# A change to a kernel

A Trainium2 kernel in Tile for eight cores. Each change is traced through the code before it is run; then its result is given, and at the end why.

## The inputs

From the reference program:

~~~python
kernel_name = 'mk_adj_resnorm_d2_adj_r2_a3da42'
~~~

The reference program's inputs, by name, type and shape, before any split over the cores:

~~~text
x: bfloat16 [4096, 64]
adj: bfloat16 [4096, 4096]
L0_gnn_W_gat: bfloat16 [64, 64]
L0_gnn_a_gat: bfloat16 [128, 1]
L0_gnn_w_ih_e: bfloat16 [192, 128]
L0_gnn_w_hh_e: bfloat16 [192, 64]
L0_gnn_b_ih_e: bfloat16 [192]
L0_gnn_b_hh_e: bfloat16 [192]
L0_gnn_w_ih_n: bfloat16 [192, 64]
L0_gnn_w_hh_n: bfloat16 [192, 64]
L0_gnn_b_ih_n: bfloat16 [192]
L0_gnn_b_hh_n: bfloat16 [192]
L1_gnn_t: bfloat16 [1]
~~~

## The kernel

This version passes the check below.

~~~python
import contextlib
import concourse.bass as bass
from concourse import mybir
from concourse.masks import make_identity
BF = mybir.dt.bfloat16
F32 = mybir.dt.float32
ALU = mybir.AluOpType
ACT = mybir.ActivationFunctionType
NEG = 9000000000000000.0
EPS = 1e-5
NT = 4
GROUPS = [list(range(8))]
CHUNKS = {0: [(0, 8), (8, 16), (16, 24), (24, 32)], 1: [(0, 16), (16, 32)],
          2: [(0, 16), (16, 32)], 3: [(0, 16), (16, 24), (24, 32)]}
RELU_DVE = {(2, 1), (3, 0), (3, 1), (3, 2)}
def input_shard_spec():
    return {"adj": (("core_a", "core_b", "hbm"), None)}
class Op:
    def __init__(self, eng, dur, due, deps, fn, take=None, give=None):
        self.eng, self.dur, self.due, self.deps, self.fn = eng, dur, due, deps, fn
        self.take, self.give, self.start, self.end = take, give, None, None
class Graph:
    def __init__(self):
        self.ops = []
    def add(self, eng, dur, due, deps, fn, **kw):
        op = Op(eng, dur, due, [d for d in deps if d is not None], fn, **kw)
        self.ops.append(op)
        return op
    def landed(self, at):
        op = Op(None, 0, 0, [], None)
        op.start, op.end = at, at
        return op
    def order(self, slots):
        free, left, done = {}, list(self.ops), []
        while left:
            best = None
            for i, op in enumerate(left):
                if any(d.end is None for d in op.deps):
                    continue
                if op.take and slots[op.take] == 0:
                    continue
                at = free.get(op.eng, 0.0)
                for d in op.deps:
                    at = max(at, d.end + (0.0 if d.eng is None else 0.2 if d.eng == "PE" and op.eng != "PE" else 0.13))
                key = (at, op.due, i)
                if best is None or key < best[0]:
                    best = (key, i, at)
            _, i, at = best
            op = left.pop(i)
            op.start, op.end = at, at + op.dur
            free[op.eng] = op.end
            if op.take:
                slots[op.take] -= 1
            if op.give:
                slots[op.give] += 1
            done.append(op)
        return sorted(done, key=lambda o: o.start)
def kernel(tc, ins, outs):
    nc = tc.nc
    adj, x = ins["adj"], ins["x"]
    out = outs[0]
    E = mybir.EngineType
    with contextlib.ExitStack() as stack:
        cp = stack.enter_context(tc.sbuf_pool(name="const", bufs=1))
        bp = stack.enter_context(tc.psum_pool(name="bank", bufs=1))
        tp = stack.enter_context(tc.psum_pool(name="tr", bufs=2))
        stack.enter_context(tc.manual_schedule(engines={E.PE, E.DVE, E.Activation, E.SP, E.Pool}))
        def sb(name, shape, dt=F32):
            return cp.tile(shape, dt, name=name)
        aT = [sb(f"aT{t}", [128, 32, 128], BF) for t in range(NT)]
        xq = sb("xq", [128, 32, 66], BF)
        x_v = x[:, :].rearrange("(k p) f -> p k f", p=128)
        wieT = sb("wieT", [128, 1, 192], BF)
        for k0 in range(0, 32, 8):
            nc.scalar.dma_start(out=xq[:, k0:k0 + 8, 0:64], in_=x_v[:, k0:k0 + 8, :])
        for t in range(NT):
            for c, (k0, k1) in enumerate(CHUNKS[t]):
                nc.sync.dma_start_transpose(out=aT[t][:, k0:k1, :],
                                            in_=adj[128 * t:128 * (t + 1), 128 * k0:128 * k1])
                if (t, c) == (1, 0):
                    nc.sync.dma_start_transpose(out=wieT[:], in_=ins["L0_gnn_w_ih_e"][:, :])
        pid = nc.gpsimd.partition_id()
        db = sb("db", [128, 4], BF)
        nc.gpsimd.dma_start(out=db[:], in_=adj[:, :].flatten()[bass.ds(pid * 512, 512, 4097)]
                            .rearrange("(t p) -> p t", p=128))
        xo = sb("xo", [128, 4, 65], BF)
        nc.gpsimd.dma_start(out=xo[:, :, 0:64],
                            in_=x[bass.ds(pid * 512, 512), :].rearrange("(t p) f -> p t f", t=4))
        idb = sb("idb", [128, 128], BF)
        make_identity(nc, idb[:])
        wnat = sb("wnat", [96, 3, 2, 64], BF)
        for n, key in enumerate(("w_hh_e", "w_hh_n", "w_ih_n")):
            nc.gpsimd.dma_start(out=wnat[:, n], in_=ins["L0_gnn_" + key][:, :].rearrange("(c p) f -> p c f", p=96))
        wg = sb("wg", [64, 64], BF)
        av = sb("av", [64, 2], BF)
        nc.gpsimd.dma_start(out=wg[:], in_=ins["L0_gnn_W_gat"][:, :])
        nc.gpsimd.dma_start(out=av[:], in_=ins["L0_gnn_a_gat"][:, :].rearrange("(c p) o -> p (c o)", p=64))
        wh = sb("wh", [66, 512], BF)
        xT = sb("xT", [66, 4, 128], BF)
        nhalf = sb("nhalf", [128, 1])
        warm = sb("warm", [128, 128], BF)
        wgT = sb("wgT", [64, 65], BF)
        nc.vector.memset(warm[:], 0.0)
        nc.vector.memset(xq[:, :, 64:65], 1.0)
        nc.vector.memset(xo[:, :, 64:65], 1.0)
        nc.vector.memset(wh[:], 0.0)
        nc.vector.memset(xT[64:66, :, :], 1.0)
        nc.vector.memset(nhalf[:], -0.5)
        nc.vector.memset(wgT[:], 0.0)
        bias = {k: ins["L0_gnn_" + k][:].rearrange("(o f) -> o f", o=1)
                for k in ("b_ih_e", "b_hh_e", "b_ih_n", "b_hh_n")}
        nc.gpsimd.dma_start(out=wh[64:65, 0:192], in_=bias["b_ih_e"])
        nc.gpsimd.dma_start(out=wh[64:65, 192:384], in_=bias["b_ih_n"])
        nc.gpsimd.dma_start(out=wh[65:66, 0:128], in_=bias["b_hh_e"][:, 0:128])
        nc.gpsimd.dma_start(out=wh[65:66, 192:320], in_=bias["b_hh_n"][:, 0:128])
        nc.gpsimd.dma_start(out=wh[65:66, 384:448], in_=bias["b_hh_e"][:, 128:192])
        nc.gpsimd.dma_start(out=wh[65:66, 448:512], in_=bias["b_hh_n"][:, 128:192])
        tl = sb("tl", [128, 1])
        nc.scalar.activation(tl[:], nhalf[:], ACT.Tanh)
        B = [bp.tile([128, 512], F32, name=f"B{i}") for i in range(6)]
        for i in range(26):
            nc.tensor.matmul(B[5][:, 0:128], warm[:], warm[:], start=(i == 0), stop=(i == 25),
                             skip_group_check=True)
        g = Graph()
        V, S, P, G = "DVE", "ACT", "PE", "POOL"
        def dv(n, mode=1, ptr=0):
            return (66 + n / mode) / 960 + 0.061 * ptr
        def ac(n, psum=True):
            return (n + (60 if psum else 112)) / 1200
        def pe(n):
            return n / 1950 + 0.01
        l_d, l_x, l_w, l_b = (g.landed(v) for v in (12.0, 12.8, 15.0, 20.5))
        df = sb("df", [128, 4])
        dh = sb("dh", [128, 4])
        cf = sb("cf", [128, 4, 4])
        xcb = sb("xcb", [128, 4, 2, 65], BF)
        xcf = sb("xcf", [128, 4, 2, 64])
        idf = sb("idf", [128, 128])
        o_df = g.add(V, dv(4), 12, [l_d], lambda: nc.vector.tensor_copy(df[:], db[:]))
        o_c = [g.add(V, dv(4), 12, [l_d], fn) for fn in (
            lambda: nc.vector.tensor_scalar(cf[:, :, 0], db[:], 0.0, -1.0, ALU.is_gt, ALU.mult),
            lambda: nc.vector.tensor_scalar(cf[:, :, 1], db[:], 0.0, -1.0, ALU.is_lt, ALU.mult),
            lambda: nc.vector.tensor_scalar(cf[:, :, 2], db[:], -1.0, 0.0, ALU.mult, ALU.min),
            lambda: nc.vector.tensor_scalar(cf[:, :, 3], db[:], -1.0, None, ALU.mult),
        )]
        o_dh = g.add(V, dv(4), 28, [l_d], lambda: nc.vector.tensor_scalar(dh[:], db[:], 0.5, None, ALU.mult))
        o_idf = g.add(V, dv(128), 13, [], lambda: nc.vector.tensor_copy(idf[:], idb[:]))
        o_xcb = g.add(V, dv(520), 13, [l_x] + o_c, lambda: nc.vector.tensor_tensor(
            xcb[:], xo[:].unsqueeze(2).to_broadcast([128, 4, 2, 65]),
            cf[:, :, 0:2].unsqueeze(3).to_broadcast([128, 4, 2, 65]), ALU.mult))
        o_xcf = g.add(V, dv(512), 13, [l_x] + o_c, lambda: nc.vector.tensor_tensor(
            xcf[:], xo[:, :, 0:64].unsqueeze(2).to_broadcast([128, 4, 2, 64]),
            cf[:, :, 2:4].unsqueeze(3).to_broadcast([128, 4, 2, 64]), ALU.mult))
        winT = sb("winT", [64, 192], BF)
        wc = sb("wc", [64, 192], BF)
        uu = sb("uu", [128, 195])
        nab = sb("nab", [64, 2, 128], BF)
        pt = {}
        def tr(key, shape, dt=BF):
            pt[key] = tp.tile(shape, dt, name="tr")
            return pt[key]
        def f_w():
            pw = tr("w", [64, 3, 2, 96])
            for n in range(3):
                for c in range(2):
                    nc.tensor.transpose(pw[:, n, c, :], wnat[:, n, c, :], idb[0:96, 0:96])
        o_w = g.add(P, pe(576), 15, [l_w], f_w, take="tr")
        def pw3():
            return pt["w"][:].rearrange("p n c f -> p n (c f)")
        o_wh = [g.add(S, ac(256), 16, [o_w], lambda: nc.scalar.copy(
                    wh[0:64, 0:384].rearrange("p (n f) -> p n f", n=2)[:, :, 0:128], pw3()[:, 0:2, 0:128])),
                g.add(S, ac(128), 16, [o_w], lambda: nc.scalar.copy(
                    wh[0:64, 384:512].rearrange("p (n f) -> p n f", n=2), pw3()[:, 0:2, 128:192]))]
        o_winT = g.add(S, ac(192), 16, [o_w] + o_wh, lambda: nc.scalar.copy(winT[:], pw3()[:, 2, :]), give="tr")
        def f_x():
            px = tr("x", [64, 5, 128])
            for s in range(4):
                nc.tensor.transpose(px[:, s, :], xo[:, s, 0:64], idb[:])
            nc.tensor.transpose(px[:, 4, 0:64], wg[:], idb[0:64, 0:64])
        o_x = g.add(P, pe(576), 15, [l_x, l_w], f_x, take="tr")
        o_xT = g.add(S, ac(512), 16, [o_x], lambda: nc.scalar.copy(xT[0:64, :, :], pt["x"][:, 0:4, :]))
        o_wgT = g.add(S, ac(64), 16, [o_x, o_xT], lambda: nc.scalar.copy(wgT[:, 0:64], pt["x"][:, 4, 0:64]), give="tr")
        o_pc = g.add(P, pe(192), 17, [o_wgT, o_winT], lambda: nc.tensor.matmul(
            tr("c", [64, 192], F32)[:], wgT[:, 0:64], winT[:], start=True, stop=True), take="tr")
        o_wc = g.add(S, ac(192), 17, [o_pc], lambda: nc.scalar.copy(wc[:], pt["c"][:]), give="tr")
        o_nab = g.add(V, dv(256), 16, [l_w], lambda: nc.vector.tensor_scalar(
            nab[:], av[:].unsqueeze(2).to_broadcast([64, 2, 128]), -1.0, None, ALU.mult))
        def f_u():
            pu = tr("u", [128, 195], F32)
            for s in range(3):
                nc.tensor.matmul(pu[:, 65 * s:65 * (s + 1)], nab[:, s % 2, :], wgT[:], start=True, stop=True,
                                 skip_group_check=True)
        o_u = g.add(P, pe(195), 17, [o_wgT, o_nab], f_u, take="tr")
        o_uu = g.add(S, ac(195), 17, [o_u], lambda: nc.scalar.copy(uu[:], pt["u"][:]), give="tr")
        LO = (0, 65, 130, 194)
        WD = (65, 65, 64, 64)
        bank = {0: (0, 0, 0, 0), 1: (1, 1, 1, 1), 2: (2, 2, 2, 2), 3: (0, 0, 1, 4)}
        pgb = {0: 3, 1: 4, 2: 5, 3: 3}
        acc_free = {}
        def acc(t, f):
            return B[bank[t][f]][:, LO[f]:LO[f] + WD[f]]
        land = {}
        at = {0: (11.8, 14.3, 15.3, 16.3), 1: (18.3, 20.4), 2: (22.3, 24.3), 3: (26.3, 27.4, 28.6)}
        for t in range(NT):
            for c in range(len(CHUNKS[t])):
                land[t, c] = g.landed(at[t][c])
        x_land = [g.landed(v) for v in (12.0, 13.0, 13.7, 14.4)]
        clock = [12.5]
        fn = {}
        main = {}
        def masks(t, c):
            k0, k1 = CHUNKS[t][c]
            n = (k1 - k0) * 128
            for f, nm in enumerate(("mp", "mn", "rl")):
                fn[f, t, c] = sb(f"{nm}{t}_{c}", [128, k1 - k0, 128], BF)
            src = aT[t][:, k0:k1, :]
            due = clock[0] - 1.5
            fn["mp", t, c] = g.add(V, dv(n, 4), due, [land[t, c]], lambda: nc.vector.tensor_scalar(
                fn[0, t, c][:], src, 0.0, None, ALU.is_gt))
            fn["mn", t, c] = g.add(V, dv(n, 4), due, [land[t, c]], lambda: nc.vector.tensor_scalar(
                fn[1, t, c][:], src, 0.0, None, ALU.is_lt))
            if (t, c) in RELU_DVE:
                fn["rl", t, c] = g.add(V, dv(n, 4), due + 0.3, [land[t, c]], lambda: nc.vector.tensor_scalar(
                    fn[2, t, c][:], src, 0.0, None, ALU.max))
            else:
                fn["rl", t, c] = g.add(S, ac(n, False), due - 0.5, [land[t, c]], lambda: nc.scalar.activation(
                    fn[2, t, c][:], src, ACT.Relu))
        def products(t, c, f, first):
            k0, k1 = CHUNKS[t][c]
            dep = [land[t, c]] if f == 3 else [fn[("mp", "mn", "rl")[f], t, c]]
            for h in range(k0, k1, 8):
                def go(h=h):
                    for k in range(h, h + 8):
                        lhsT = aT[t][:, k, :] if f == 3 else fn[f, t, c][:, k - k0, :]
                        nc.tensor.matmul(acc(t, f), lhsT, xq[:, k, 0:WD[f]], start=False, stop=False,
                                         skip_group_check=True)
                main.setdefault((t, f), []).append(
                    g.add(P, pe(8 * WD[f]), clock[0], dep + [x_land[h // 8], first[f]], go))
                clock[0] += pe(8 * WD[f])
        def corrections(t, deps):
            w = (E.PE,)
            b = bank[t]
            def go_b():
                nc.tensor.matmul(B[b[0]][:, 0:130], idb[:], xcb[:, t].rearrange("p c f -> p (c f)"),
                                 start=True, stop=False, skip_group_check=True)
            pb = g.add(P, pe(130), clock[0], [o_xcb] + deps[b[0]], go_b)
            if b[2] == b[3]:
                def go_f():
                    nc.tensor.matmul(B[b[2]][:, 130:258], idf[:], xcf[:, t].rearrange("p c f -> p (c f)"),
                                     start=False, stop=False, skip_group_check=True)
                pf = g.add(P, pe(512), clock[0], [o_xcf, o_idf, pb], go_f)
                return [pb, pb, pf, pf]
            pr = []
            for f in (2, 3):
                def go_1(f=f):
                    nc.tensor.matmul(acc(t, f), idf[:], xcf[:, t, f - 2, :], start=True, stop=False,
                                     skip_group_check=True)
                pr.append(g.add(P, pe(256), clock[0], [o_xcf, o_idf] + deps[b[f]], go_1))
            return [pb, pb] + pr
        mine = sb("mine", [128, 4, 64], BF)
        every = sb("every", [128, 4, 8, 64], BF)
        def tail(t, end, readers):
            last = t == NT - 1
            w = {}
            def W(name, shape, dt=F32):
                w[name] = sb(f"{name}{t}", shape, dt)
                return w[name]
            pg = B[pgb[t]]
            pn = B[bank[t][0]][:, 0:130].rearrange("p (c f) -> p c f", c=2)
            accP = B[bank[t][0]][:, 0:130]
            cnt = pn[:, :, 64]
            x_t = xo[:, t, 0:64]
            A = {}
            def op(name, eng, dur, before, deps, fnc, **kw):
                A[name] = g.add(eng, dur, end - before, [A.get(d, None) if isinstance(d, str) else d for d in deps],
                                fnc, **kw)
            PN = main[t, 0] + main[t, 1]
            RA = main[t, 2] + main[t, 3]
            if not last:
                PN = PN + RA
            op("pgx", P, pe(512), 6.5, [o_xT, l_b, l_w] + o_wh + readers.get(pgb[t], []), lambda: nc.tensor.matmul(
                pg[:], xT[:, t, :], wh[:], start=True, stop=False, skip_group_check=True))
            s_b = W("s_b", [128, 2, 64], BF)
            op("s_b", S, ac(128), 6.5, PN, lambda: nc.scalar.copy(s_b[:], pn[:, :, 0:64]))
            sT = W("sT", [128, 128], BF)
            op("T1", P, pe(128), 6.2, ["s_b"], lambda: nc.tensor.transpose(
                tr(("s", t), [128, 128])[:], s_b[:].rearrange("p c f -> p (c f)"), idb[:]), take="tr")
            op("sT", S, ac(128), 6.0, ["T1"], lambda: nc.scalar.copy(sT[:], pt["s", t][:]), give="tr")
            op("gs", P, pe(192), 5.8, ["sT", "pgx"], lambda: nc.tensor.matmul(
                pg[:, 0:192], sT[:], wieT[:, 0, :], start=False, stop=False, skip_group_check=True))
            fe = W("fe", [128, 2])
            jk = [W(f"jk{c}_", [128, 130]) for c in range(2)]
            for c in range(2):
                op(f"f{c}", V, dv(130), 6.6, PN + [o_uu], lambda c=c: nc.vector.scalar_tensor_tensor(
                    jk[c][:], accP, 1.0, uu[:, 65 * c:65 * c + 130], ALU.mult, ALU.mult, accum_out=fe[:, c:c + 1]))
            ng, fl2, fk = W("ng", [128, 2]), W("fl2", [128, 2]), W("fk", [128, 2])
            op("ng", V, dv(2), 6.4, PN, lambda: nc.vector.tensor_scalar(ng[:], cnt, 0.0, NEG, ALU.is_le, ALU.mult))
            op("fl2", V, dv(2), 6.2, ["f0", "f1"], lambda: nc.vector.scalar_tensor_tensor(
                fl2[:], fe[:], 0.2, fe[:], ALU.mult, ALU.min))
            op("fk", V, dv(2), 6.0, ["fl2", "ng"], lambda: nc.vector.tensor_tensor(fk[:], fl2[:], ng[:], ALU.add))
            mx = W("mx", [128, 1])
            op("mx", V, dv(2), 5.8, ["fk"], lambda: nc.vector.scalar_tensor_tensor(
                mx[:], fk[:, 0:1], NEG, fk[:, 1:2], ALU.min, ALU.min))
            ex = W("ex", [128, 3])
            op("ex", S, ac(2), 5.6, ["mx"], lambda: nc.scalar.activation(
                ex[:, 1:3], fk[:], ACT.Exp, bias=mx[:], scale=-1.0))
            den, jk2, ri, ww = W("den", [128, 1]), W("jk2", [128, 2]), W("ri", [128, 1]), W("ww", [128, 3])
            op("den", V, dv(2), 5.3, ["ex"], lambda: nc.vector.scalar_tensor_tensor(
                jk2[:], cnt, 1.0, ex[:, 1:3], ALU.max, ALU.mult, accum_out=den[:]))
            op("exd", V, dv(2), 5.3, ["ex"], lambda: nc.vector.tensor_tensor(
                ex[:, 0:1], ex[:, 1:2], ex[:, 2:3], ALU.subtract))
            op("ri", V, dv(1), 5.1, ["den"], lambda: nc.vector.reciprocal(ri[:], den[:]))
            op("ww", V, dv(3, 1, 1), 4.9, ["ri", "exd"], lambda: nc.vector.tensor_scalar(
                ww[:], ex[:], ri[:], None, ALU.mult))
            g1, gb = W("g1", [128, 64]), W("gb", [128, 64], BF)
            op("g1", S, ac(64), 4.7, ["ww"] + main[t, 2], lambda: nc.scalar.activation(
                g1[:], acc(t, 2), ACT.Copy, scale=ww[:, 0:1]))
            op("gb", V, dv(64, 1, 1), 4.5, ["g1"] + main[t, 3], lambda: nc.vector.scalar_tensor_tensor(
                gb[:], acc(t, 3), ww[:, 2:3], g1[:], ALU.mult, ALU.add))
            gT = W("gT", [64, 128], BF)
            op("T2", P, pe(128), 4.2, ["gb"], lambda: nc.tensor.transpose(
                tr(("g", t), [64, 128])[:], gb[:], idb[:]), take="tr")
            op("gT", S, ac(128), 4.0, ["T2"], lambda: nc.scalar.copy(gT[:], pt["g", t][:]), give="tr")
            th, t1, npre, nn = (W(n, [128, 2, s]) for n, s in (("th", 128), ("t1", 64), ("npre", 64), ("nn", 64)))
            pg2 = pg[:, 0:384].rearrange("p (a f) -> p a f", a=2)
            pgh = pg[:, 384:512].rearrange("p (a f) -> p a f", a=2)
            dn, zd, s1 = (W(n, [128, 2, 64]) for n in ("dn", "zd", "s1"))
            y = W("y", [128, 64])
            def gru(a, b, sfx, deps, due):
                s, n = slice(a, b), b - a
                op("th" + sfx, S, ac(128 * n), due, deps, lambda: nc.scalar.activation(
                    th[:, s, :], pg2[:, s, 0:128], ACT.Tanh, scale=0.5))
                op("t1" + sfx, V, dv(64 * n), due - 0.4, ["th" + sfx], lambda: nc.vector.scalar_tensor_tensor(
                    t1[:, s, :], th[:, s, 0:64], 1.0, pgh[:, s, :], ALU.add, ALU.mult))
                op("np" + sfx, V, dv(64 * n), due - 0.7, ["t1" + sfx], lambda: nc.vector.scalar_tensor_tensor(
                    npre[:, s, :], t1[:, s, :], 0.5, pg2[:, s, 128:192], ALU.mult, ALU.add))
                op("nn" + sfx, S, ac(64 * n, False), due - 1.0, ["np" + sfx], lambda: nc.scalar.activation(
                    nn[:, s, :], npre[:, s, :], ACT.Tanh))
            def blend(a, b, sfx, due, pool=False):
                s, n = slice(a, b), b - a
                if pool:
                    op("dn" + sfx, G, 0.4, due, ["nn" + sfx, l_x], lambda: nc.gpsimd.tensor_tensor(
                        dn[:, s, :], x_t.unsqueeze(1).to_broadcast([128, n, 64]), nn[:, s, :], ALU.subtract))
                else:
                    op("dn" + sfx, V, dv(64 * n), due, ["nn" + sfx, l_x], lambda: nc.vector.tensor_tensor(
                        dn[:, s, :], x_t.unsqueeze(1).to_broadcast([128, n, 64]), nn[:, s, :], ALU.subtract))
                op("zd" + sfx, V, dv(64 * n), due - 0.3, ["dn" + sfx], lambda: nc.vector.scalar_tensor_tensor(
                    zd[:, s, :], th[:, s, 64:128], 1.0, dn[:, s, :], ALU.add, ALU.mult))
                op("s1" + sfx, V, dv(64 * n), due - 0.6, ["zd" + sfx], lambda: nc.vector.scalar_tensor_tensor(
                    s1[:, s, :], zd[:, s, :], 0.5, nn[:, s, :], ALU.mult, ALU.add))
            if not last:
                op("gg", P, pe(192), 3.7, ["gT", "gs", o_wc], lambda: nc.tensor.matmul(
                    pg[:, 192:384], gT[:], wc[:], start=False, stop=True, skip_group_check=True))
                gru(0, 2, "", ["gg"], 3.4)
                blend(0, 2, "", 2.2)
                s2 = W("s2", [128, 64])
                op("s2", V, dv(64), 1.4, ["s1"], lambda: nc.vector.tensor_tensor(
                    s2[:], s1[:, 0, :], s1[:, 1, :], ALU.add))
                op("y", V, dv(64, 1, 1), 1.2, ["s2", o_df], lambda: nc.vector.scalar_tensor_tensor(
                    y[:], s2[:], df[:, t:t + 1], x_t, ALU.mult, ALU.add))
            else:
                gru(0, 1, "e", ["gs"], 5.6)
                blend(0, 1, "e", 4.4)
                xe, xd, omd, zx, base, mm = (W(n, [128, 64]) for n in ("xe", "xd", "omd", "zx", "base", "mm"))
                op("xe", V, dv(64, 1, 1), 3.6, ["s1e", o_df], lambda: nc.vector.scalar_tensor_tensor(
                    xe[:], s1[:, 0, :], df[:, t:t + 1], x_t, ALU.mult, ALU.add))
                op("xd", V, dv(64, 1, 1), 5.0, [o_dh, l_x], lambda: nc.vector.tensor_scalar(
                    xd[:], x_t, dh[:, t:t + 1], None, ALU.mult))
                op("gg", P, pe(192), 3.7, ["gT", "gs", "npe", o_wc], lambda: nc.tensor.matmul(
                    pg[:, 192:384], gT[:], wc[:], start=False, stop=True, skip_group_check=True))
                gru(1, 2, "n", ["gg"], 3.4)
                op("omd", V, dv(64, 1, 1), 2.95, ["thn", o_dh], lambda: nc.vector.tensor_scalar(
                    omd[:], th[:, 1, 64:128], 1.0, dh[:, t:t + 1], ALU.subtract, ALU.mult))
                op("zx", V, dv(64), 2.5, ["thn", "xd"], lambda: nc.vector.scalar_tensor_tensor(
                    zx[:], th[:, 1, 64:128], 1.0, xd[:], ALU.add, ALU.mult))
                op("base", V, dv(64), 2.4, ["zx", "xe"], lambda: nc.vector.tensor_tensor(
                    base[:], zx[:], xe[:], ALU.add))
                op("mm", V, dv(64), 2.0, ["nnn", "omd"], lambda: nc.vector.tensor_tensor(
                    mm[:], omd[:], nn[:, 1, :], ALU.mult))
                op("y", V, dv(64), 1.6, ["mm", "base"], lambda: nc.vector.tensor_tensor(
                    y[:], base[:], mm[:], ALU.subtract))
            st, mv, qv, rs = W("st", [128, 6]), W("mv", [128, 2]), W("qv", [128, 1]), W("rs", [128, 1])
            op("st", V, dv(64), 1.2, ["y"], lambda: nc.vector.bn_stats(st[:], y[:]))
            op("mv", V, dv(8), 1.0, ["st"], lambda: nc.vector.bn_aggr(mv[:], st[:]))
            op("qv", V, dv(1), 0.8, ["mv"], lambda: nc.vector.tensor_scalar(
                qv[:], mv[:, 1:2], (0.81 + EPS) / 0.81, EPS * EPS / 0.81, ALU.mult, ALU.add))
            op("rs", G, 0.505, 0.6, ["qv"], lambda: nc.gpsimd.tensor_tensor(rs[:], qv[:], nhalf[:], ALU.pow))
            op("out", V, dv(64, 1, 2), 0.0, ["rs"], lambda: nc.vector.tensor_scalar(
                mine[:, t, :], y[:], mv[:, 0:1], rs[:], ALU.subtract, ALU.mult))
            return A
        FREE = {b: [] for b in range(6)}
        tails = {}
        for t in range(NT):
            first = corrections(t, FREE)
            for c in range(len(CHUNKS[t])):
                if t < NT - 1:
                    masks(t, c)
                    for f in (3, 0, 1, 2):
                        products(t, c, f, first)
                else:
                    masks(t, c)
            if t == NT - 1:
                for fs in ((0, 1), (2,), (3,)):
                    for c in range(len(CHUNKS[t])):
                        for f in fs:
                            products(t, c, f, first)
            end = clock[0] + (6.5, 6.5, 7.5, 4.7)[t]
            tails[t] = A = tail(t, end, FREE)
            FREE[bank[t][0]] = [A[n] for n in ("s_b", "f0", "f1", "ng", "den", "g1", "gb")]
            FREE[pgb[t]] = [A[n] for n in (("npe", "npn") if t == NT - 1 else ("np", "th", "t1"))]
        marks = []
        for t in range(NT):
            for c, (k0, k1) in enumerate(CHUNKS[t]):
                marks.append((aT[t][:, k1 - 1, 127:128], land[t, c]))
        marks.append((wieT[:, 0, 191:192], land[1, 0]))
        m_ops = [g.add(G, 0.124, 0.0, [lnd], lambda n=n, s=s: nc.gpsimd.tensor_copy(every[:, 0, 0, n:n + 1], s))
                 for n, (s, lnd) in enumerate(marks)]
        hold = {}
        def enter():
            hold["cc"] = stack.enter_context(
                tc.collective(replica_groups=GROUPS, shared_outs=[every[:]], sems=NT))
        o_cc = g.add(G, 0.1, 0.0, m_ops, enter)
        ready = g.add("X", 2.5, 0.0, [o_cc], lambda: None)
        out_v = out[:, :].rearrange("(r t p) f -> t p r f", r=8, t=4)
        def send(t):
            cc = hold["cc"]
            inc = cc.remote_dma_broadcast_einops(every[:, t], mine[:, t, :], remote_sem=cc.sems[t],
                                                 repeat="R p f -> S p R f")
            cc.wait_inc(cc.sems[t], inc, acquire=[every[:, t]])
            nc.sync.dma_start(out=out_v[t], in_=every[:, t])
        prev = None
        for t in range(NT):
            prev = g.add(G, 0.1, 100.0 + t, [tails[t]["out"], ready, prev], lambda t=t: send(t))
        order = g.order({"tr": 2})
        if False:
            for o in order:
                print(o.eng, o.start, o.end)
        for op in order:
            op.fn()
~~~

## The check

Each version is built for the chip and then run in the instruction-level simulator with its race detector on. The run must end, and the outputs must be finite and agree with the reference within bounds. A version can fail by a data race, a semaphore race, a deadlock, NaN or inf, wrong values, a read of memory that it has not written, or a refusal by the build. The simulator fills memory that was never written with NaN and refuses most reads of bytes that still belong to an earlier tile. Tile gives a tile its slot at its first write; tiles of one tag take their slots in the order in which the code first writes them, while other ready work may be reordered; a deadlock over slots is found when the kernel is built.

## Change 1, to the kernel above

~~~diff
--- before.py
+++ after.py
@@ -10,9 +10,10 @@
 EPS = 1e-5
 NT = 4
 GROUPS = [list(range(8))]
+LOADS = {0: [(0, 8), (8, 16), (16, 32)], 1: [(0, 16), (16, 32)], 2: [(0, 32)], 3: [(0, 16), (16, 24), (24, 32)]}
 CHUNKS = {0: [(0, 8), (8, 16), (16, 24), (24, 32)], 1: [(0, 16), (16, 32)],
           2: [(0, 16), (16, 32)], 3: [(0, 16), (16, 24), (24, 32)]}
-RELU_DVE = {(2, 1), (3, 0), (3, 1), (3, 2)}
+RELU_DVE = {(0, 0), (3, 1), (3, 2)}
 def input_shard_spec():
     return {"adj": (("core_a", "core_b", "hbm"), None)}
 class Op:
@@ -70,43 +71,52 @@
         aT = [sb(f"aT{t}", [128, 32, 128], BF) for t in range(NT)]
         xq = sb("xq", [128, 32, 66], BF)
         x_v = x[:, :].rearrange("(k p) f -> p k f", p=128)
-        wieT = sb("wieT", [128, 1, 192], BF)
-        for k0 in range(0, 32, 8):
-            nc.scalar.dma_start(out=xq[:, k0:k0 + 8, 0:64], in_=x_v[:, k0:k0 + 8, :])
-        for t in range(NT):
-            for c, (k0, k1) in enumerate(CHUNKS[t]):
+        wieT = sb("wieT", [128, 192], BF)
+        nhalf = sb("nhalf", [128, 1])
+        warm = sb("warm", [128, 128], BF)
+        wh = sb("wh", [128, 512], BF)
+        xT = sb("xT", [128, 4, 128], BF)
+        xo = sb("xo", [128, 4, 65], BF)
+        wgT = sb("wgT", [64, 65], BF)
+        wc = sb("wc", [128, 192], BF)
+        gbs = [sb(f"gb{t}", [128, 128], BF) for t in range(NT)]
+        nc.vector.memset(nhalf[:], -0.5)
+        nc.vector.memset(warm[:], 0.0)
+        nc.vector.memset(xo[:, :, 64:65], 1.0)
+        nc.vector.memset(wh[:], 0.0)
+        nc.vector.memset(xq[:, :, 64:65], 1.0)
+        nc.vector.memset(xT[64:128, :, :], 0.0)
+        nc.vector.memset(xT[64:66, :, :], 1.0)
+        nc.vector.memset(wgT[:], 0.0)
+        nc.vector.memset(wc[:], 0.0)
+        def load_x(k0, k1):
+            nc.scalar.dma_start(out=xq[:, k0:k1, 0:64], in_=x_v[:, k0:k1, :])
+        tl = sb("tl", [128, 1])
+        load_x(0, 8)
+        nc.scalar.activation(tl[:], nhalf[:], ACT.Tanh)
+        load_x(8, 16)
+        load_x(16, 32)
+        for t in range(NT):
+            for k0, k1 in LOADS[t]:
                 nc.sync.dma_start_transpose(out=aT[t][:, k0:k1, :],
                                             in_=adj[128 * t:128 * (t + 1), 128 * k0:128 * k1])
-                if (t, c) == (1, 0):
-                    nc.sync.dma_start_transpose(out=wieT[:], in_=ins["L0_gnn_w_ih_e"][:, :])
+        idb = sb("idb", [128, 128], BF)
+        make_identity(nc, idb[:])
         pid = nc.gpsimd.partition_id()
         db = sb("db", [128, 4], BF)
+        nc.gpsimd.dma_start(out=xo[:, :, 0:64],
+                            in_=x[bass.ds(pid * 512, 512), :].rearrange("(t p) f -> p t f", t=4))
         nc.gpsimd.dma_start(out=db[:], in_=adj[:, :].flatten()[bass.ds(pid * 512, 512, 4097)]
                             .rearrange("(t p) -> p t", p=128))
-        xo = sb("xo", [128, 4, 65], BF)
-        nc.gpsimd.dma_start(out=xo[:, :, 0:64],
-                            in_=x[bass.ds(pid * 512, 512), :].rearrange("(t p) f -> p t f", t=4))
-        idb = sb("idb", [128, 128], BF)
-        make_identity(nc, idb[:])
+        wg = sb("wg", [64, 64], BF)
+        av = sb("av", [64, 2], BF)
         wnat = sb("wnat", [96, 3, 2, 64], BF)
+        wien = sb("wien", [96, 2, 128], BF)
+        nc.gpsimd.dma_start(out=wg[:], in_=ins["L0_gnn_W_gat"][:, :])
         for n, key in enumerate(("w_hh_e", "w_hh_n", "w_ih_n")):
             nc.gpsimd.dma_start(out=wnat[:, n], in_=ins["L0_gnn_" + key][:, :].rearrange("(c p) f -> p c f", p=96))
-        wg = sb("wg", [64, 64], BF)
-        av = sb("av", [64, 2], BF)
-        nc.gpsimd.dma_start(out=wg[:], in_=ins["L0_gnn_W_gat"][:, :])
+        nc.gpsimd.dma_start(out=wien[:], in_=ins["L0_gnn_w_ih_e"][:, :].rearrange("(c p) f -> p c f", p=96))
         nc.gpsimd.dma_start(out=av[:], in_=ins["L0_gnn_a_gat"][:, :].rearrange("(c p) o -> p (c o)", p=64))
-        wh = sb("wh", [66, 512], BF)
-        xT = sb("xT", [66, 4, 128], BF)
-        nhalf = sb("nhalf", [128, 1])
-        warm = sb("warm", [128, 128], BF)
-        wgT = sb("wgT", [64, 65], BF)
-        nc.vector.memset(warm[:], 0.0)
-        nc.vector.memset(xq[:, :, 64:65], 1.0)
-        nc.vector.memset(xo[:, :, 64:65], 1.0)
-        nc.vector.memset(wh[:], 0.0)
-        nc.vector.memset(xT[64:66, :, :], 1.0)
-        nc.vector.memset(nhalf[:], -0.5)
-        nc.vector.memset(wgT[:], 0.0)
         bias = {k: ins["L0_gnn_" + k][:].rearrange("(o f) -> o f", o=1)
                 for k in ("b_ih_e", "b_hh_e", "b_ih_n", "b_hh_n")}
         nc.gpsimd.dma_start(out=wh[64:65, 0:192], in_=bias["b_ih_e"])
@@ -115,11 +125,11 @@
         nc.gpsimd.dma_start(out=wh[65:66, 192:320], in_=bias["b_hh_n"][:, 0:128])
         nc.gpsimd.dma_start(out=wh[65:66, 384:448], in_=bias["b_hh_e"][:, 128:192])
         nc.gpsimd.dma_start(out=wh[65:66, 448:512], in_=bias["b_hh_n"][:, 128:192])
-        tl = sb("tl", [128, 1])
-        nc.scalar.activation(tl[:], nhalf[:], ACT.Tanh)
+        for t in range(NT):
+            nc.gpsimd.memset(gbs[t][:, 64:128], 0.0)
         B = [bp.tile([128, 512], F32, name=f"B{i}") for i in range(6)]
-        for i in range(26):
-            nc.tensor.matmul(B[5][:, 0:128], warm[:], warm[:], start=(i == 0), stop=(i == 25),
+        for i in range(31):
+            nc.tensor.matmul(B[5][:, 0:128], warm[:], warm[:], start=(i == 0), stop=(i == 30),
                              skip_group_check=True)
         g = Graph()
         V, S, P, G = "DVE", "ACT", "PE", "POOL"
@@ -129,7 +139,7 @@
             return (n + (60 if psum else 112)) / 1200
         def pe(n):
             return n / 1950 + 0.01
-        l_d, l_x, l_w, l_b = (g.landed(v) for v in (12.0, 12.8, 15.0, 20.5))
+        l_d, l_x, l_w, l_b = (g.landed(v) for v in (14.2, 13.8, 17.5, 20.0))
         df = sb("df", [128, 4])
         dh = sb("dh", [128, 4])
         cf = sb("cf", [128, 4, 4])
@@ -152,9 +162,7 @@
             xcf[:], xo[:, :, 0:64].unsqueeze(2).to_broadcast([128, 4, 2, 64]),
             cf[:, :, 2:4].unsqueeze(3).to_broadcast([128, 4, 2, 64]), ALU.mult))
         winT = sb("winT", [64, 192], BF)
-        wc = sb("wc", [64, 192], BF)
         uu = sb("uu", [128, 195])
-        nab = sb("nab", [64, 2, 128], BF)
         pt = {}
         def tr(key, shape, dt=BF):
             pt[key] = tp.tile(shape, dt, name="tr")
@@ -180,27 +188,31 @@
         o_x = g.add(P, pe(576), 15, [l_x, l_w], f_x, take="tr")
         o_xT = g.add(S, ac(512), 16, [o_x], lambda: nc.scalar.copy(xT[0:64, :, :], pt["x"][:, 0:4, :]))
         o_wgT = g.add(S, ac(64), 16, [o_x, o_xT], lambda: nc.scalar.copy(wgT[:, 0:64], pt["x"][:, 4, 0:64]), give="tr")
+        def f_e():
+            pwe = tr("e", [128, 2, 96])
+            for c in range(2):
+                nc.tensor.transpose(pwe[:, c, :], wien[:, c, :], idb[0:96, 0:96])
+        o_e = g.add(P, pe(192), 15, [l_w], f_e, take="tr")
+        o_wie = g.add(S, ac(192), 16, [o_e], lambda: nc.scalar.copy(
+            wieT[:], pt["e"][:].rearrange("p c f -> p (c f)")), give="tr")
         o_pc = g.add(P, pe(192), 17, [o_wgT, o_winT], lambda: nc.tensor.matmul(
             tr("c", [64, 192], F32)[:], wgT[:, 0:64], winT[:], start=True, stop=True), take="tr")
-        o_wc = g.add(S, ac(192), 17, [o_pc], lambda: nc.scalar.copy(wc[:], pt["c"][:]), give="tr")
-        o_nab = g.add(V, dv(256), 16, [l_w], lambda: nc.vector.tensor_scalar(
-            nab[:], av[:].unsqueeze(2).to_broadcast([64, 2, 128]), -1.0, None, ALU.mult))
+        o_wc = g.add(S, ac(192), 17, [o_pc], lambda: nc.scalar.copy(wc[0:64, :], pt["c"][:]), give="tr")
         def f_u():
             pu = tr("u", [128, 195], F32)
             for s in range(3):
-                nc.tensor.matmul(pu[:, 65 * s:65 * (s + 1)], nab[:, s % 2, :], wgT[:], start=True, stop=True,
+                nc.tensor.matmul(pu[:, 65 * s:65 * (s + 1)], av[:, s % 2:s % 2 + 1].to_broadcast([64, 128]), wgT[:], start=True, stop=True,
                                  skip_group_check=True)
-        o_u = g.add(P, pe(195), 17, [o_wgT, o_nab], f_u, take="tr")
-        o_uu = g.add(S, ac(195), 17, [o_u], lambda: nc.scalar.copy(uu[:], pt["u"][:]), give="tr")
+        o_u = g.add(P, pe(195), 17, [o_wgT, l_w], f_u, take="tr")
+        o_uu = g.add(S, ac(195), 17, [o_u], lambda: nc.scalar.mul(uu[:], pt["u"][:], -1.0), give="tr")
         LO = (0, 65, 130, 194)
         WD = (65, 65, 64, 64)
         bank = {0: (0, 0, 0, 0), 1: (1, 1, 1, 1), 2: (2, 2, 2, 2), 3: (0, 0, 1, 4)}
         pgb = {0: 3, 1: 4, 2: 5, 3: 3}
-        acc_free = {}
         def acc(t, f):
             return B[bank[t][f]][:, LO[f]:LO[f] + WD[f]]
         land = {}
-        at = {0: (11.8, 14.3, 15.3, 16.3), 1: (18.3, 20.4), 2: (22.3, 24.3), 3: (26.3, 27.4, 28.6)}
+        at = {0: (11.8, 14.3, 17.1, 17.1), 1: (19.0, 21.0), 2: (24.6, 24.6), 3: (26.5, 27.5, 28.6)}
         for t in range(NT):
             for c in range(len(CHUNKS[t])):
                 land[t, c] = g.landed(at[t][c])
@@ -208,6 +220,7 @@
         clock = [12.5]
         fn = {}
         main = {}
+        FREE = {b: [] for b in range(6)}
         def masks(t, c):
             k0, k1 = CHUNKS[t][c]
             n = (k1 - k0) * 128
@@ -225,38 +238,35 @@
             else:
                 fn["rl", t, c] = g.add(S, ac(n, False), due - 0.5, [land[t, c]], lambda: nc.scalar.activation(
                     fn[2, t, c][:], src, ACT.Relu))
-        def products(t, c, f, first):
+        def products(t, c, f, begin):
             k0, k1 = CHUNKS[t][c]
             dep = [land[t, c]] if f == 3 else [fn[("mp", "mn", "rl")[f], t, c]]
+            b = bank[t][f]
             for h in range(k0, k1, 8):
-                def go(h=h):
+                opens = b not in begin
+                def go(h=h, opens=opens):
                     for k in range(h, h + 8):
                         lhsT = aT[t][:, k, :] if f == 3 else fn[f, t, c][:, k - k0, :]
-                        nc.tensor.matmul(acc(t, f), lhsT, xq[:, k, 0:WD[f]], start=False, stop=False,
+                        nc.tensor.matmul(acc(t, f), lhsT, xq[:, k, 0:WD[f]], start=opens and k == h, stop=False,
                                          skip_group_check=True)
-                main.setdefault((t, f), []).append(
-                    g.add(P, pe(8 * WD[f]), clock[0], dep + [x_land[h // 8], first[f]], go))
+                o = g.add(P, pe(8 * WD[f]), clock[0],
+                          dep + [x_land[h // 8]] + (FREE[b] if opens else [begin[b]]), go)
+                main.setdefault((t, f), []).append(o)
+                begin.setdefault(b, o)
                 clock[0] += pe(8 * WD[f])
-        def corrections(t, deps):
-            w = (E.PE,)
+        def corrections(t, begin):
             b = bank[t]
+            due = clock[0] - 0.8
             def go_b():
                 nc.tensor.matmul(B[b[0]][:, 0:130], idb[:], xcb[:, t].rearrange("p c f -> p (c f)"),
-                                 start=True, stop=False, skip_group_check=True)
-            pb = g.add(P, pe(130), clock[0], [o_xcb] + deps[b[0]], go_b)
-            if b[2] == b[3]:
-                def go_f():
-                    nc.tensor.matmul(B[b[2]][:, 130:258], idf[:], xcf[:, t].rearrange("p c f -> p (c f)"),
-                                     start=False, stop=False, skip_group_check=True)
-                pf = g.add(P, pe(512), clock[0], [o_xcf, o_idf, pb], go_f)
-                return [pb, pb, pf, pf]
-            pr = []
+                                 start=False, stop=False, skip_group_check=True)
+            pb = g.add(P, pe(130), due, [o_xcb, begin[b[0]]], go_b)
+            main[t, 0].append(pb)
             for f in (2, 3):
                 def go_1(f=f):
-                    nc.tensor.matmul(acc(t, f), idf[:], xcf[:, t, f - 2, :], start=True, stop=False,
+                    nc.tensor.matmul(acc(t, f), idf[:], xcf[:, t, f - 2, :], start=False, stop=False,
                                      skip_group_check=True)
-                pr.append(g.add(P, pe(256), clock[0], [o_xcf, o_idf] + deps[b[f]], go_1))
-            return [pb, pb] + pr
+                main[t, f].append(g.add(P, pe(256), due, [o_xcf, o_idf, begin[b[f]]], go_1))
         mine = sb("mine", [128, 4, 64], BF)
         every = sb("every", [128, 4, 8, 64], BF)
         def tail(t, end, readers):
@@ -286,8 +296,8 @@
             op("T1", P, pe(128), 6.2, ["s_b"], lambda: nc.tensor.transpose(
                 tr(("s", t), [128, 128])[:], s_b[:].rearrange("p c f -> p (c f)"), idb[:]), take="tr")
             op("sT", S, ac(128), 6.0, ["T1"], lambda: nc.scalar.copy(sT[:], pt["s", t][:]), give="tr")
-            op("gs", P, pe(192), 5.8, ["sT", "pgx"], lambda: nc.tensor.matmul(
-                pg[:, 0:192], sT[:], wieT[:, 0, :], start=False, stop=False, skip_group_check=True))
+            op("gs", P, pe(192), 5.8, ["sT", "pgx", o_wie], lambda: nc.tensor.matmul(
+                pg[:, 0:192], sT[:], wieT[:], start=False, stop=False, skip_group_check=True))
             fe = W("fe", [128, 2])
             jk = [W(f"jk{c}_", [128, 130]) for c in range(2)]
             for c in range(2):
@@ -304,22 +314,28 @@
             ex = W("ex", [128, 3])
             op("ex", S, ac(2), 5.6, ["mx"], lambda: nc.scalar.activation(
                 ex[:, 1:3], fk[:], ACT.Exp, bias=mx[:], scale=-1.0))
-            den, jk2, ri, ww = W("den", [128, 1]), W("jk2", [128, 2]), W("ri", [128, 1]), W("ww", [128, 3])
+            den, jk2, ww = W("den", [128, 1]), W("jk2", [128, 2]), W("ww", [128, 3])
             op("den", V, dv(2), 5.3, ["ex"], lambda: nc.vector.scalar_tensor_tensor(
                 jk2[:], cnt, 1.0, ex[:, 1:3], ALU.max, ALU.mult, accum_out=den[:]))
-            op("exd", V, dv(2), 5.3, ["ex"], lambda: nc.vector.tensor_tensor(
+            eng, ve = (V, nc.vector) if last else (G, nc.gpsimd)
+            op("exd", eng, 0.12, 5.3, ["ex"], lambda: ve.tensor_tensor(
                 ex[:, 0:1], ex[:, 1:2], ex[:, 2:3], ALU.subtract))
-            op("ri", V, dv(1), 5.1, ["den"], lambda: nc.vector.reciprocal(ri[:], den[:]))
-            op("ww", V, dv(3, 1, 1), 4.9, ["ri", "exd"], lambda: nc.vector.tensor_scalar(
-                ww[:], ex[:], ri[:], None, ALU.mult))
-            g1, gb = W("g1", [128, 64]), W("gb", [128, 64], BF)
+            if last:
+                ri = W("ri", [128, 1])
+                op("ri", V, dv(1), 5.1, ["den"], lambda: nc.vector.reciprocal(ri[:], den[:]))
+                op("ww", V, dv(3, 1, 1), 4.9, ["ri", "exd"], lambda: nc.vector.tensor_scalar(
+                    ww[:], ex[:], ri[:], None, ALU.mult))
+            else:
+                op("ww", G, 0.15, 4.9, ["den", "exd"], lambda: nc.gpsimd.tensor_scalar(
+                    ww[:], ex[:], den[:], None, ALU.divide))
+            g1, gb = W("g1", [128, 64]), gbs[t]
             op("g1", S, ac(64), 4.7, ["ww"] + main[t, 2], lambda: nc.scalar.activation(
                 g1[:], acc(t, 2), ACT.Copy, scale=ww[:, 0:1]))
             op("gb", V, dv(64, 1, 1), 4.5, ["g1"] + main[t, 3], lambda: nc.vector.scalar_tensor_tensor(
-                gb[:], acc(t, 3), ww[:, 2:3], g1[:], ALU.mult, ALU.add))
-            gT = W("gT", [64, 128], BF)
+                gb[:, 0:64], acc(t, 3), ww[:, 2:3], g1[:], ALU.mult, ALU.add))
+            gT = W("gT", [128, 128], BF)
             op("T2", P, pe(128), 4.2, ["gb"], lambda: nc.tensor.transpose(
-                tr(("g", t), [64, 128])[:], gb[:], idb[:]), take="tr")
+                tr(("g", t), [128, 128])[:], gb[:], idb[:]), take="tr")
             op("gT", S, ac(128), 4.0, ["T2"], lambda: nc.scalar.copy(gT[:], pt["g", t][:]), give="tr")
             th, t1, npre, nn = (W(n, [128, 2, s]) for n, s in (("th", 128), ("t1", 64), ("npre", 64), ("nn", 64)))
             pg2 = pg[:, 0:384].rearrange("p (a f) -> p a f", a=2)
@@ -352,9 +368,9 @@
                 op("gg", P, pe(192), 3.7, ["gT", "gs", o_wc], lambda: nc.tensor.matmul(
                     pg[:, 192:384], gT[:], wc[:], start=False, stop=True, skip_group_check=True))
                 gru(0, 2, "", ["gg"], 3.4)
-                blend(0, 2, "", 2.2)
+                blend(0, 2, "", 2.2, True)
                 s2 = W("s2", [128, 64])
-                op("s2", V, dv(64), 1.4, ["s1"], lambda: nc.vector.tensor_tensor(
+                op("s2", G, 0.25, 1.4, ["s1"], lambda: nc.gpsimd.tensor_tensor(
                     s2[:], s1[:, 0, :], s1[:, 1, :], ALU.add))
                 op("y", V, dv(64, 1, 1), 1.2, ["s2", o_df], lambda: nc.vector.scalar_tensor_tensor(
                     y[:], s2[:], df[:, t:t + 1], x_t, ALU.mult, ALU.add))
@@ -382,37 +398,41 @@
             st, mv, qv, rs = W("st", [128, 6]), W("mv", [128, 2]), W("qv", [128, 1]), W("rs", [128, 1])
             op("st", V, dv(64), 1.2, ["y"], lambda: nc.vector.bn_stats(st[:], y[:]))
             op("mv", V, dv(8), 1.0, ["st"], lambda: nc.vector.bn_aggr(mv[:], st[:]))
-            op("qv", V, dv(1), 0.8, ["mv"], lambda: nc.vector.tensor_scalar(
+            op("qv", eng, 0.12, 0.8, ["mv"], lambda: ve.tensor_scalar(
                 qv[:], mv[:, 1:2], (0.81 + EPS) / 0.81, EPS * EPS / 0.81, ALU.mult, ALU.add))
             op("rs", G, 0.505, 0.6, ["qv"], lambda: nc.gpsimd.tensor_tensor(rs[:], qv[:], nhalf[:], ALU.pow))
-            op("out", V, dv(64, 1, 2), 0.0, ["rs"], lambda: nc.vector.tensor_scalar(
-                mine[:, t, :], y[:], mv[:, 0:1], rs[:], ALU.subtract, ALU.mult))
+            if last:
+                op("out", V, dv(64, 1, 2), 0.0, ["rs"], lambda: nc.vector.tensor_scalar(
+                    mine[:, t, :], y[:], mv[:, 0:1], rs[:], ALU.subtract, ALU.mult))
+            else:
+                nm = W("nm", [128, 1])
+                op("nm", G, 0.15, 0.3, ["rs"], lambda: nc.gpsimd.tensor_scalar(
+                    nm[:], mv[:, 0:1], rs[:], -1.0, ALU.mult, ALU.mult))
+                op("out", S, ac(64, False), 0.0, ["nm"], lambda: nc.scalar.activation(
+                    mine[:, t, :], y[:], ACT.Identity, bias=nm[:], scale=rs[:]))
             return A
-        FREE = {b: [] for b in range(6)}
         tails = {}
         for t in range(NT):
-            first = corrections(t, FREE)
+            begin = {}
             for c in range(len(CHUNKS[t])):
+                masks(t, c)
                 if t < NT - 1:
-                    masks(t, c)
                     for f in (3, 0, 1, 2):
-                        products(t, c, f, first)
-                else:
-                    masks(t, c)
+                        products(t, c, f, begin)
             if t == NT - 1:
                 for fs in ((0, 1), (2,), (3,)):
                     for c in range(len(CHUNKS[t])):
                         for f in fs:
-                            products(t, c, f, first)
+                            products(t, c, f, begin)
+            corrections(t, begin)
             end = clock[0] + (6.5, 6.5, 7.5, 4.7)[t]
             tails[t] = A = tail(t, end, FREE)
             FREE[bank[t][0]] = [A[n] for n in ("s_b", "f0", "f1", "ng", "den", "g1", "gb")]
             FREE[pgb[t]] = [A[n] for n in (("npe", "npn") if t == NT - 1 else ("np", "th", "t1"))]
         marks = []
         for t in range(NT):
-            for c, (k0, k1) in enumerate(CHUNKS[t]):
-                marks.append((aT[t][:, k1 - 1, 127:128], land[t, c]))
-        marks.append((wieT[:, 0, 191:192], land[1, 0]))
+            for k0, k1 in LOADS[t]:
+                marks.append((aT[t][:, k1 - 1, 127:128], land[t, [c[1] for c in CHUNKS[t]].index(k1)]))
         m_ops = [g.add(G, 0.124, 0.0, [lnd], lambda n=n, s=s: nc.gpsimd.tensor_copy(every[:, 0, 0, n:n + 1], s))
                  for n, (s, lnd) in enumerate(marks)]
         hold = {}
@@ -432,8 +452,5 @@
         for t in range(NT):
             prev = g.add(G, 0.1, 100.0 + t, [tails[t]["out"], ready, prev], lambda t=t: send(t))
         order = g.order({"tr": 2})
-        if False:
-            for o in order:
-                print(o.eng, o.start, o.end)
         for op in order:
             op.fn()
~~~

### Trace

1. Hunks in order.
   - `LOADS` is added; `RELU_DVE` becomes {(0,0),(3,1),(3,2)}.
   - Setup: `wieT` is [128,192]; `wh` and `xT` grow to 128 partitions, `wc` and `gbs[t]` are padded to 128; memsets move earlier; x loads are split 8/8/16; transposes follow `LOADS`; `wien` is loaded on Pool.
   - `gbs` padding is zeroed on Pool; warm-up is 31 matmuls into B[5]; landing estimates change.
   - `nab` goes: `f_u` takes `av[...]` broadcast, `uu` is scaled by -1. `f_e` and `o_wie` take a `tr` tile.
   - `products` opens each bank and `corrections` comes last. `gs` reads `wieT[:]`.
   - Tail: `exd`, `ww`, `dn`, `s2`, `qv`, `nm` go to Pool and `out` to ACT for t<3; `T2`/`gT` are 128 wide.
   - Marks follow `LOADS`.

2. Loads against chunks. t=0: (0,8),(8,16),(16,32) cover chunks ending 8,16,24,32. t=1: two halves. t=2: (0,32) covers both chunks. t=3: three. All 32 k-blocks of every `aT[t]` are written. Is the [128,4096] bf16 transpose legal? The source is 2-byte, partition count 128, destination SBUF, issued from SP. It meets the listed rules; no size limit is shown that it breaks. All transposes now share the SP stream, so no second transposing stream exists.

3. x: 8+8+16 blocks fill `xq` columns 0:64, and the memset fills 64. Column 65 is never written; the widest read is `0:WD[f]` = 0:65. Closed.

4. Padding. `xT[64:128]`=0, then `xT[64:66]`=1 on the same engine, then `xT[0:64]` from ACT. `wh` is zero over 128 rows, DMAs fill rows 64 and 65, and ACT fills 0:64. `pgx` has K=128 on both sides; rows 66 to 127 contribute 0·0. `wc` is zeroed in full, then `wc[0:64,:]` is copied. `gbs[t][:,64:128]` is zeroed by Pool, and 0:64 is written by `gb`. `T2` reads 128×128 and writes a [128,128] bf16 tile; `gT` is [128,128]; `gg` is K=128, M=128, N=192. Everything read has a writer earlier in the code, and Tile supplies the waits.

5. `wieT`. `w_ih_e` is [192,128]; `wien` is [96,2,128]. Each transpose takes [96,128] with `idb[0:96,0:96]` to [128,96]. Flattening (c f) gives column 96c+p = original row, which equals the old `wieT`. The second block starts at byte 192, a 4-byte multiple, and each run has an even count, so 2-byte transpose pairing is correct. `gs` has `o_wie` in its list, so the write comes before the read.

6. `f_u`. `av[:, s%2:s%2+1].to_broadcast([64,128])` is stationary with step 0, bf16, dim 0 stepping one row. Can the weights have step 0? The Trainium skill's TensorE page gives the fast weight load column steps from -1,023 to 1,024, which includes 0. The moving operand is [64,65]. The result `pu` is +a·W, and `scalar.mul(..., -1.0)` restores the sign exactly. Column 64 is zero from `wgT`'s memset. Three starting matmuls in one bank do not accumulate, so clearing bits costs nothing.

7. PSUM flags. t=0: `begin` is empty; the first call is f=3, h=0, bank 0, so `opens` is true and k=0 has start=True. At k=1, start=False adds into 194:258. f=0 h=0 finds bank 0 in `begin`, start=False; its bits are clear, so it overwrites 0:65 once and adds after. A middle trip, f=1, c=2, h=16, adds. The closures bind `opens` by default argument. Can another product run before the opener? Each depends on `begin[b]`, so its start is after the opener's end and the sort keeps this order; the PSUM page of the Trainium skill says matmul writes land in issue order.

8. Corrections: `go_b` spans 0:130, start=False. If it comes before f=1's first product, columns 65:130 have clear bits and are overwritten, then added to. `go_1` for f=2,3 does the same in fp32. Each is appended to `main`, so `s_b`, `f0`, `g1`, `gb` come after them; for t=3, `PN` holds `pb`.

9. t=3 banks (0,0,1,4). f=0 c=0 opens bank 0 after FREE[0] (tile 0's readers); f=1 does not open. f=2 opens bank 1 after FREE[1], tile 1's accumulator readers. f=3 opens bank 4 after FREE[4] = `np`,`th`,`t1` of tile 1, the last readers of that gate bank. `FREE` is filled before these calls. Does bank 3 for `pgx` at t=3 wait? `readers.get(3)` gives tile 0's list. No stale clear is found.

10. `tr` slots, two. Setup now has w, x, e, c, u. `order` decrements on take and increments on give, but sorts by start; could a third take sort before the give that freed it? That needs PE idle while the give is late. With estimates: w and x are taken near 18; ACT has relu (0,2), (0,3), then (1,0) to about 20.8, so `winT` starts near 21.7. PE meanwhile has the rest of tile 0 to about 20, then tile 1 chunk 0, its first product ready at 19.0. PE's free time therefore reaches the give's start before e is picked. c and u follow similarly under tile 1 work. In the tails each transpose is followed by one ACT copy, and T2 depends on a chain separate from its own T1, so at most about two are live. No inversion appears, although this is an estimate by hand.

11. Pool operands: `exd`, `ww`, `dn`, `s2`, `qv`, `nm` read `ex`, `den`, `nn`, `xo`, `s1`, `mv`, `rs`, all SBUF. None is PSUM; `zd` stays on DVE, `s1` too. Is `zd` fed by PSUM? It reads `th`, SBUF. `divide` with a pointer scalar computes ex/den, equal to the old product. The Trainium skill does not say whether Pool lacks divide; `pow` is already used there. Pool-to-Pool reads (`exd`→`ww`, `qv`→`rs`→`nm`) get Tile's dependencies, and partitions match.

12. `out` for t<3: y·rs + (-mean·rs) equals (y-mean)·rs. `nm`=mv0·rs·(-1), fp32. `mine` is bf16 as before.

13. Marks: 3+2+1+3 = 9 columns in `every[:,0,0,:]`. `.index(k1)`: 8→0, 16→1, 32→3 at t=0; 32→1 at t=2. Each transpose has a mark before `enter`; remote writes stay after all transposes, also with `wieT`'s transpose gone. Does a Pool wait in `send(t)` cycle with later Pool arithmetic? Every core sends tile t before waiting for it, and tile t's result is needed only from its own tail. No cycle.

14. Names: `acc_free`, `nab` and `ri` for t<3 have no remaining reader. `gb=gbs[t]` names are unique. `ve` and `eng` are local to each `tail` call.

15. Weighing: no certain fault. The riskiest new access is the bank opened by a product while corrections and other groups use start=False; the `[begin[b]]` dependency closes it. Left over are the step-0 weights, Pool divide, and slot order. The forecast is a pass.

Verdict before the run: it passes the check (chance of passing: 82 in 100).

### Result

The version was refused by the build.

~~~text
AssertionError: tensor_scalar on nc.gpsimd: op0=divide and op1=bypass must each be one of bypass, add, subtract, mult, max, min, is_equal, is_gt, is_ge, is_le, is_lt, the Pool engine's TENSOR_SCALAR op set (neuron-cc: NCC_IXCG966 "Instruction engine check failed (Pool)"; a bit-vector op pair is a Vector-engine-only form there, NCC_IBIR766). not_equal and the bit-vector ops run on nc.vector.tensor_scalar; divide, pow, mod and abs_max on neither engine's tensor_scalar
~~~

## Trying a fix

The build refuses `op0=divide` in a `tensor_scalar` on `nc.gpsimd`; `op1=bypass` is the omitted second operation and is allowed. The only such call is the new `ww` for t<3, which divides `ex` by `den`. Step 11 of the trace inferred from `pow` that Pool could divide, but that `pow` is in `rs`, a `tensor_tensor`. The message also bars `divide` from the Vector engine's `tensor_scalar`, so moving the call is no cure. The other new Pool `tensor_scalar` calls, `qv` (`mult`, `add`) and `nm` (`mult`, `mult`), use listed operations. A repair has to supply 1/`den` before a `mult`. The last tile already does this with `nc.vector.reciprocal`, so `ri` is made for every tile, while `ww` stays on Pool.

~~~diff
--- before.py
+++ after.py
@@ -321,12 +321,12 @@
             op("exd", eng, 0.12, 5.3, ["ex"], lambda: ve.tensor_tensor(
                 ex[:, 0:1], ex[:, 1:2], ex[:, 2:3], ALU.subtract))
+            ri = W("ri", [128, 1])
+            op("ri", V, dv(1), 5.1, ["den"], lambda: nc.vector.reciprocal(ri[:], den[:]))
             if last:
-                ri = W("ri", [128, 1])
-                op("ri", V, dv(1), 5.1, ["den"], lambda: nc.vector.reciprocal(ri[:], den[:]))
                 op("ww", V, dv(3, 1, 1), 4.9, ["ri", "exd"], lambda: nc.vector.tensor_scalar(
                     ww[:], ex[:], ri[:], None, ALU.mult))
             else:
-                op("ww", G, 0.15, 4.9, ["den", "exd"], lambda: nc.gpsimd.tensor_scalar(
-                    ww[:], ex[:], den[:], None, ALU.divide))
+                op("ww", G, 0.15, 4.9, ["ri", "exd"], lambda: nc.gpsimd.tensor_scalar(
+                    ww[:], ex[:], ri[:], None, ALU.mult))
             g1, gb = W("g1", [128, 64]), gbs[t]
             op("g1", S, ac(64), 4.7, ["ww"] + main[t, 2], lambda: nc.scalar.activation(
~~~

`mult` is in the printed Pool set, and `ri` is written on the Vector engine before `ww` reads it, so the refusal should go. The values are those of the kernel that passed. Each of the first three tiles gains one `ri` tile of four bytes per partition and one Vector operation, which can shift the estimated order. The step-0 weights of `f_u` and the order of the two `tr` slots remain untested and carry most of the risk. Chance of passing: 77 in 100.

The patched version passed the check.

The run confirms that `mult` on Pool with a Vector `ri` builds, and that the whole patched version passes in the simulator; it was not run on a chip. It cures the fault and gives up only the Pool divide by `den`: one reciprocal per tile returns to Vector for t<3. The step-0 weights and the `tr` order passed within the whole, but no run tested either alone. The check asked for no other edit.

## Why change 1 failed

The rule comes from the message and goes by instruction as well as by engine: each op of a Pool `tensor_scalar` must belong to that instruction's own set, and divide has no place in `tensor_scalar` on Vector either. Before the change `ww` was a Vector `tensor_scalar` with `mult`, fed by `nc.vector.reciprocal`, so no divide was ever asked of a `tensor_scalar`.

On a chip. The build refuses this version, so no program exists and nothing reaches a chip.

The trace in hindsight. Step 11 met the line and let it go. It tested the memory space and the algebra, but not whether the op belongs to that instruction's set, and the message excludes `pow` from `tensor_scalar` too, so the precedent does not carry. The printed code gave a sign: no passing `tensor_scalar` used divide, and the old path took `reciprocal` and then `ALU.mult`. Step 15 still listed Pool divide as open, yet forecast a pass.

Step 10 is loose as well: its slot order rests on rough times, and "c and u follow similarly" was not worked out; the run of the patched version met no slot fault. Step 13 rests on a wrong premise although its "No cycle" holds: it treats `cc.wait_inc` in `send(t)` as a wait on Pool. Called as here, it only declares the count that the semaphore will gain and holds no engine; what waits is this core's later access to `every[:, t]`, here the output DMA on `nc.sync`.

To carry over. When a change moves arithmetic to Pool or swaps a reciprocal and multiply for a divide, check each ALU op against the set of that exact instruction on that engine. An op accepted in `tensor_tensor` is no evidence for `tensor_scalar`.
